# Conditioned transformer block: modulated RMS norm, masked attention, gated MLP

A Trainium2 kernel in raw Bass, and a series of changes to it. Each change is traced through the code, then its result is given.

The kernel runs 2048 tokens as 4 groups of 4 tiles of 128 rows, with weights split once into hi and lo parts and kept in SBUF. The Tensor engine does the projections, scores, transposes and MLP products; Scalar does squares, exponentials, SiLU and hi parts; Vector does lo parts, masking, normalising and residual adds; Pool builds k_diag, subtracts the row maxima, computes inverse roots and adds biases; Sync loads x and stores y. Attention of group g is interleaved with the MLP of group g - 1 in stage_x and stage_y, with the first and last groups peeled off a hardware loop. Buffers such as gate, ps_m and y are reused across tiles and groups. Hand-overs between engines use counting semaphores, with thresholds in the stages computed from the global tile, chunk or group index.

## The inputs

The reference program's inputs, by name, type and shape:

~~~text
x: float32 [32, 64, 256]
cond_1024: float32 [32, 256]
mask_BxS_ik0: int32 [32, 64]
L0_cond_norm_w: float32 [256]
L0_cond_scale_w: float32 [256, 256]
L0_cond_scale_b: float32 [256]
L0_cond_shift_w: float32 [256, 256]
L0_cond_shift_b: float32 [256]
L0_cond_qkv_w: float32 [768, 256]
L0_cond_proj_w: float32 [256, 256]
L0_cond_proj_b: float32 [256]
L0_cond_mlp_w1: float32 [2048, 256]
L0_cond_mlp_b1: float32 [2048]
L0_cond_mlp_w2: float32 [256, 1024]
L0_cond_mlp_b2: float32 [256]
~~~

## The kernel

This version passes the check below.

~~~python
from contextlib import ExitStack
import concourse.bass as bass
from concourse import mybir
F32 = mybir.dt.float32
F32R = mybir.dt.float32r
BF16 = mybir.dt.bfloat16
F16 = mybir.dt.float16
I32 = mybir.dt.int32
ALU = mybir.AluOpType
ACT = mybir.ActivationFunctionType
AX_X = mybir.AxisListType.X
P = 128
BATCH, SEQ, C = 32, 64, 256
HEADS = 16
D = C // HEADS
F = 4 * C
TILES = 4
GTOK = TILES * P
GROUPS = BATCH * SEQ // GTOK
BT = P // SEQ
BG = TILES * BT
NT = GROUPS * TILES
CK = C // P
HC = HEADS // CK
FJ = F // P
PAIRS = HEADS // 2
SCALE = float(D) ** -0.5
EPS = 1e-6
MASKED = -1.0e30
EXP_SHIFT = 9.7
VW = D + 1
WCH = 1024
QK_AT, V_AT = 0, CK * 2 * C
PR_AT = V_AT + CK * C
W1_AT = PR_AT + CK * C
W2_AT = W1_AT + CK * 2 * F
W_COLS = W2_AT + FJ * C
W_CHUNKS = W_COLS // WCH
SCALE_B, SHIFT_B, NORM_W, MLP_B1 = 0, CK, 2 * CK, 3 * CK
VEC_COLS = 3 * CK + 2 * FJ
def block_kernel(nc, x, cond_t, mask, weights, mod_w, vecs, rows, out):
    x_v = x.rearrange("(g t p) c -> g p t c", g=GROUPS, t=TILES)
    out_v = out.rearrange("(n p) c -> n p c", p=P)
    with ExitStack() as ctx:
        def sb(name, shape, dt=F32):
            return ctx.enter_context(nc.sbuf_tensor(name, shape, dt))
        def ps(name, shape):
            return ctx.enter_context(nc.psum_tensor(name, shape, F32))
        def sem(name):
            return ctx.enter_context(nc.semaphore(name))
        w_hi = sb("w_hi", [P, W_COLS], F32R)
        w_lo = sb("w_lo", [P, W_COLS], F32R)
        w_raw = sb("w_raw", [P, 2, WCH])
        vec = sb("vec", [P, VEC_COLS])
        proj_b = sb("proj_b", [P, C])
        mlp_b2 = sb("mlp_b2", [P, C])
        ident = sb("ident", [P, P])
        head_rows = sb("head_rows", [P, HC])
        exp_shift = sb("exp_shift", [P, 1])
        neg_half = sb("neg_half", [P, TILES])
        cond = sb("cond", [P, CK, BATCH])
        scale_w = sb("scale_w", [P, CK, BATCH])
        shift = sb("shift", [P, CK, BATCH])
        mask_add = sb("mask_add", [P, NT, SEQ])
        all_masked = sb("all_masked", [P, NT])
        score_mul = sb("score_mul", [P, NT])
        x_in = sb("x_in", [P, TILES, C])
        x_nrm = sb("x_nrm", [P, TILES, C])
        x_res = sb("x_res", [P, TILES, C])
        x_ssq = sb("x_ssq", [P, TILES])
        x_pow = sb("x_pow", [P, TILES])
        x_inv = sb("x_inv", [P, TILES])
        x1 = sb("x1", [P, TILES, C])
        x1_nrm = sb("x1_nrm", [P, TILES, C])
        x1_ssq = sb("x1_ssq", [P, TILES])
        x1_pow = sb("x1_pow", [P, TILES])
        x1_inv = sb("x1_inv", [P, TILES])
        y = sb("y", [P, TILES, C])
        h_full = sb("h_full", [P, CK, GTOK])
        h1_hi = sb("h1_hi", [P, CK, GTOK], F32R)
        h1_lo = sb("h1_lo", [P, CK, GTOK], F32R)
        h2_hi = sb("h2_hi", [P, CK, GTOK], F32R)
        h2_lo = sb("h2_lo", [P, CK, GTOK], F32R)
        q_t = sb("q_t", [P, CK, GTOK])
        k_t = sb("k_t", [P, CK, GTOK])
        k_diag = sb("k_diag", [P, 2, CK, BT, HC * SEQ])
        s_sb = sb("s_sb", [P, 2, HEADS * SEQ])
        s_max = sb("s_max", [P, 2, HEADS])
        p_hi = sb("p_hi", [P, PAIRS, P], F16)
        p_lo = sb("p_lo", [P, PAIRS, P], F16)
        v_part = sb("v_part", [P, 3, PAIRS, 2, D], BF16)
        v_rest = sb("v_rest", [P, C])
        v_diag = sb("v_diag", [P, 2, PAIRS, 3, BT, 2, VW], BF16)
        sum_inv = sb("sum_inv", [P, 2, HC])
        o_sb = sb("o_sb", [P, C])
        o_hi = sb("o_hi", [P, C], F32R)
        o_lo = sb("o_lo", [P, C], F32R)
        gate = sb("gate", [P, 2, GTOK])
        g_hi = sb("g_hi", [P, FJ, GTOK], F32R)
        g_lo = sb("g_lo", [P, FJ, GTOK], F32R)
        mask_raw = s_sb[:, 0, :].bitcast(I32).rearrange("p (n k) -> p n k", k=SEQ)
        mod_sb = s_sb[:, 1, :].rearrange("p (s k n) -> p s k n", s=2, k=CK)
        ps_s = ps("ps_s", [P, 2, 512])
        ps_p = ps("ps_p", [P, 2, 512])
        ps_c = ps("ps_c", [P, 2, 512])
        ps_m = ps("ps_m", [P, 2, 512])
        wqk = [w[:, QK_AT:V_AT].rearrange("p (k n) -> p k n", k=CK) for w in (w_hi, w_lo)]
        wv = [w[:, V_AT:PR_AT].rearrange("p (k n) -> p k n", k=CK) for w in (w_hi, w_lo)]
        wpr = [w[:, PR_AT:W1_AT].rearrange("p (k n) -> p k n", k=CK) for w in (w_hi, w_lo)]
        w1 = [w[:, W1_AT:W2_AT].rearrange("p (k n) -> p k n", k=CK) for w in (w_hi, w_lo)]
        w2 = [w[:, W2_AT:W_COLS].rearrange("p (j n) -> p j n", j=FJ) for w in (w_hi, w_lo)]
        h1, h2, o_t, g_t = (h1_hi, h1_lo), (h2_hi, h2_lo), (o_hi, o_lo), (g_hi, g_lo)
        PARTS = ((0, 0), (0, 1), (1, 0))
        vec_loaded, rows_loaded, cond_loaded = sem("vec_loaded"), sem("rows_loaded"), sem("cond_loaded")
        mask_loaded, mod_loaded = sem("mask_loaded"), sem("mod_loaded")
        w_loaded = [sem("w_loaded_even"), sem("w_loaded_odd")]
        w_hi_done, w_lo_done = sem("w_hi_done"), sem("w_lo_done")
        ident_ready, consts_ready = sem("ident_ready"), sem("consts_ready")
        vdiag_ready, mask_step, mod_step = sem("vdiag_ready"), sem("mask_step"), sem("mod_step")
        cond_silu, mod_done, heads_ready = sem("cond_silu"), sem("mod_done"), sem("heads_ready")
        x_loaded, x_squared, x_powed = sem("x_loaded"), sem("x_squared"), sem("x_powed")
        x_inverted, x_normed, x_biased = sem("x_inverted"), sem("x_normed"), sem("x_biased")
        xt_done, h1_scaled, h1_full = sem("xt_done"), sem("h1_scaled"), sem("h1_full")
        h1_hi_done, h1_lo_done = sem("h1_hi_done"), sem("h1_lo_done")
        k_done, k_copied, q_done, q_copied = sem("k_done"), sem("k_copied"), sem("q_done"), sem("q_copied")
        kdiag_built, s_done, s_masked = sem("kdiag_built"), sem("s_done"), sem("s_masked")
        max_done, max_subtracted, exp_done = sem("max_done"), sem("max_subtracted"), sem("exp_done")
        pt_done, p_hi_done, p_lo_done = sem("pt_done"), sem("p_hi_done"), sem("p_lo_done")
        v_done, v1_done, v_rest_done = sem("v_done"), sem("v1_done"), sem("v_rest_done")
        v2_done, v3_done, vdiag_built = sem("v2_done"), sem("v3_done"), sem("vdiag_built")
        pv_done, sum_inverted, o_done = sem("pv_done"), sem("sum_inverted"), sem("o_done")
        ot_done, o_hi_done, o_lo_done = sem("ot_done"), sem("o_hi_done"), sem("o_lo_done")
        proj_done, x1_done = sem("proj_done"), sem("x1_done")
        x1_squared, x1_powed, x1_inverted = sem("x1_squared"), sem("x1_powed"), sem("x1_inverted")
        x1_normed, y_biased = sem("x1_normed"), sem("y_biased")
        x1t_done, h2_scaled, h2_full = sem("x1t_done"), sem("h2_scaled"), sem("h2_full")
        h2_hi_done, h2_lo_done = sem("h2_hi_done"), sem("h2_lo_done")
        gate_done, up_done, silu_done = sem("gate_done"), sem("up_done"), sem("silu_done")
        g_done, g_hi_done, g_lo_done = sem("g_done"), sem("g_hi_done"), sem("g_lo_done")
        down_done, y_done, y_stored = sem("down_done"), sem("y_done"), sem("y_stored")
        block = ctx.enter_context(nc.Block())
        is0 = lambda g: isinstance(g, int) and g == 0
        @block.sync
        def _(sp):
            sp.dma_start(vec[:], vecs).then_inc(vec_loaded, 16)
            sp.dma_start(cond[:], cond_t).then_inc(cond_loaded, 16)
            def load_x(g):
                if not is0(g):
                    sp.wait_ge(x_normed, TILES * g)
                    sp.wait_ge(x_biased, TILES * g)
                src = x_v[g] if isinstance(g, int) else x_v[bass.ds(g, 1)].rearrange("a p t c -> (a p) t c")
                sp.dma_start(x_in[:], src).then_inc(x_loaded, 16)
            def load_w(s):
                if s >= 2:
                    sp.wait_ge(w_hi_done, s - 1)
                    sp.wait_ge(w_lo_done, s - 1)
                sp.dma_start(w_raw[:, s % 2, :], weights[:, s * WCH:(s + 1) * WCH]).then_inc(w_loaded[s % 2], 16)
            load_x(0)
            load_w(0)
            sp.dma_start(proj_b[:], rows[0:1, :].broadcast_to([P, C])).then_inc(rows_loaded, 16)
            sp.dma_start(mlp_b2[:], rows[1:2, :].broadcast_to([P, C])).then_inc(rows_loaded, 16)
            for s in range(1, W_CHUNKS):
                load_w(s)
            load_x(1)
            def store_y(g):
                for t in range(TILES):
                    n = TILES * g + t
                    sp.wait_ge(y_done, n + 1)
                    dst = out_v[n] if isinstance(n, int) else out_v[bass.ds(n, 1)].rearrange("a p c -> (a p) c")
                    sp.dma_start(dst, y[:, t, :]).then_inc(y_stored, 16)
            with sp.Fori(1, GROUPS - 1) as g:
                load_x(g + 1)
                store_y(g - 1)
            store_y(GROUPS - 2)
            store_y(GROUPS - 1)
            sp.wait_ge(y_stored, 16 * NT)
        @block.tensor
        def _(pe):
            def product(dst, lhs, rhs, lhs_at, rhs_at, n):
                for k in range(n):
                    for a, b in PARTS:
                        last = pe.matmul(dst, lhs[a][:, k, lhs_at], rhs[b][:, k, rhs_at],
                                         start=(k == 0 and (a, b) == PARTS[0]),
                                         stop=(k == n - 1 and (a, b) == PARTS[-1]))
                return last
            def modulation():
                pe.wait_ge(cond_silu, 1)
                pe.wait_ge(mod_loaded, 16)
                for s in range(2):
                    for m in range(CK):
                        for k in range(CK):
                            last = pe.matmul(ps_m[:, s, m * BATCH:(m + 1) * BATCH],
                                             mod_sb[:, s, k, m * P:(m + 1) * P], cond[:, k, :],
                                             start=(k == 0), stop=(k == CK - 1))
                    last.then_inc(mod_done, 1)
            def x_transposed(g):
                pe.wait_ge(x_normed, TILES * g + TILES)
                for c in range(CK):
                    if not is0(g):
                        pe.wait_ge(p_lo_done, 2 * TILES * g)
                    for t in range(TILES):
                        last = pe.transpose(ps_p[:, c, t * P:(t + 1) * P], x_nrm[:, t, c * P:(c + 1) * P], ident[:])
                    last.then_inc(xt_done, 1)
            def k_proj(g):
                pe.wait_ge(h1_lo_done, CK * g + CK)
                for c in range(CK):
                    if not is0(g):
                        pe.wait_ge(s_masked, 2 * TILES * g - 1 + c)
                    product(ps_s[:, c, :], wqk, h1, slice(C + c * P, C + (c + 1) * P), slice(0, GTOK), CK)\
                        .then_inc(k_done, 1)
            def q_proj(g):
                for c in range(CK):
                    pe.wait_ge(k_copied, CK * g + c + 1)
                    product(ps_s[:, c, :], wqk, h1, slice(c * P, (c + 1) * P), slice(0, GTOK), CK)\
                        .then_inc(q_done, 1)
            def v_proj(g, t):
                n = TILES * g + t
                if t == 0:
                    pe.wait_ge(h1_scaled, CK * g + CK)
                elif t == 1:
                    pe.wait_ge(v_rest_done, n)
                else:
                    pe.wait_ge(p_lo_done, 2 * (n - 2) + 1)
                product(ps_p[:, 0, 0:C], h1, wv, slice(t * P, (t + 1) * P), slice(0, C), CK).then_inc(v_done, 1)
            def scores(g, t):
                n = TILES * g + t
                pe.wait_ge(kdiag_built, n + 1)
                pe.wait_ge(q_copied, CK * g + CK)
                for c in range(CK):
                    if t > 0:
                        pe.wait_ge(s_masked, 2 * n - 1 + c)
                    for b in range(BT):
                        last = pe.matmul(ps_s[b * SEQ:(b + 1) * SEQ, c, :],
                                         q_t[:, c, t * P + b * SEQ:t * P + (b + 1) * SEQ],
                                         k_diag[:, t % 2, c, b, :], start=True, stop=True)
                    last.then_inc(s_done, 1)
            def p_transposed(g, t):
                n = TILES * g + t
                pe.wait_ge(exp_done, n + 1)
                pe.wait_ge(v_rest_done, TILES * g + min(t + 2, TILES))
                if t > 0:
                    pe.wait_ge(p_lo_done, 2 * n)
                for half in range(2):
                    for j in range(4):
                        at = (half * 4 + j) * P
                        last = pe.transpose(ps_p[:, half, j * P:(j + 1) * P], s_sb[:, t % 2, at:at + P], ident[:])
                    last.then_inc(pt_done, 1)
            def p_times_v(g, t):
                n = TILES * g + t
                pe.wait_ge(vdiag_built, 4 * n + 4)
                if t > 0:
                    pe.wait_ge(o_lo_done, n)
                    pe.wait_ge(x1_done, n)
                elif not is0(g):
                    pe.wait_ge(h2_scaled, CK * g)
                for half in range(2):
                    pe.wait_ge(p_lo_done, 2 * n + half + 1)
                    for j in range(4):
                        pair = half * 4 + j
                        dst = ps_c[:, half, 0:BT * 4 * 2 * VW]\
                            .rearrange("p (b j n) -> p b j n", b=BT, j=4)[:, :, j, :]
                        terms = [(p_hi, 0), (p_hi, 1), (p_hi, 2), (p_lo, 0), (p_lo, 1)]
                        for i, (part, v) in enumerate(terms):
                            last = pe.matmul(dst, part[:, pair, :],
                                             v_diag[:, t % 2, pair, v].rearrange("p b h n -> p b (h n)"),
                                             start=(i == 0), stop=(i == len(terms) - 1))
                last.then_inc(pv_done, 1)
            def o_transposed(g, t):
                pe.wait_ge(o_done, 2 * (TILES * g + t) + 2)
                for c in range(CK):
                    last = pe.transpose(ps_c[:, 0, c * P:(c + 1) * P], o_sb[:, c * P:(c + 1) * P], ident[:])
                last.then_inc(ot_done, 1)
            def projection(g, t):
                pe.wait_ge(o_lo_done, TILES * g + t + 1)
                o_v = [o[:, :].rearrange("p (k n) -> p k n", k=CK) for o in o_t]
                product(ps_c[:, 1, 0:C], o_v, wpr, slice(0, P), slice(0, C), CK).then_inc(proj_done, 1)
            def x1_transposed(g):
                pe.wait_ge(x1_normed, TILES * g + TILES)
                pe.wait_ge(o_lo_done, TILES * g + TILES)
                pe.wait_ge(x1_done, TILES * g + TILES)
                for c in range(CK):
                    for t in range(TILES):
                        last = pe.transpose(ps_c[:, c, t * P:(t + 1) * P], x1_nrm[:, t, c * P:(c + 1) * P], ident[:])
                    last.then_inc(x1t_done, 1)
            def mlp_gate(m, j):
                n = FJ * m + j
                if j == 0:
                    pe.wait_ge(h2_lo_done, CK * m + CK)
                    pe.wait_ge(y_done, TILES * m)
                else:
                    pe.wait_ge(silu_done, n)
                product(ps_m[:, 0, :], w1, h2, slice(j * P, (j + 1) * P), slice(0, GTOK), CK).then_inc(gate_done, 1)
            def mlp_up(m, j):
                n = FJ * m + j
                if j > 0:
                    pe.wait_ge(g_done, n)
                product(ps_m[:, 1, :], w1, h2, slice(F + j * P, F + (j + 1) * P), slice(0, GTOK), CK)\
                    .then_inc(up_done, 1)
            def mlp_down(m, t):
                n = TILES * m + t
                if t == 0:
                    pe.wait_ge(g_lo_done, FJ * m + FJ)
                elif t >= 2:
                    pe.wait_ge(y_done, n - 1)
                product(ps_m[:, t % 2, 0:C], g_t, w2, slice(t * P, (t + 1) * P), slice(0, C), FJ)\
                    .then_inc(down_done, 1)
            def stage_x(g, m):
                for t in range(TILES):
                    if m is not None:
                        mlp_gate(m, 2 * t)
                    p_transposed(g, t)
                    if m is not None:
                        mlp_up(m, 2 * t)
                        mlp_gate(m, 2 * t + 1)
                    p_times_v(g, t)
                    if m is not None:
                        mlp_up(m, 2 * t + 1)
                    o_transposed(g, t)
                    if t + 2 < TILES:
                        v_proj(g, t + 2)
                        scores(g, t + 2)
                    projection(g, t)
            def stage_y(g, m, more):
                if more:
                    x_transposed(g + 1)
                if m is not None:
                    mlp_down(m, 0)
                    mlp_down(m, 1)
                if more:
                    k_proj(g + 1)
                x1_transposed(g)
                if more:
                    q_proj(g + 1)
                if m is not None:
                    mlp_down(m, 2)
                if more:
                    v_proj(g + 1, 0)
                    scores(g + 1, 0)
                if m is not None:
                    mlp_down(m, 3)
                if more:
                    v_proj(g + 1, 1)
                    scores(g + 1, 1)
            pe.wait_ge(ident_ready, 2)
            modulation()
            x_transposed(0)
            pe.wait_ge(w_lo_done, 2)
            k_proj(0)
            q_proj(0)
            for t in range(2):
                v_proj(0, t)
                scores(0, t)
            pe.wait_ge(vdiag_ready, 1)
            stage_x(0, None)
            stage_y(0, None, True)
            pe.wait_ge(w_lo_done, W_CHUNKS)
            with pe.Fori(1, GROUPS - 1) as g:
                stage_x(g, g - 1)
                stage_y(g, g - 1, True)
            last = GROUPS - 1
            stage_x(last, last - 1)
            stage_y(last, last - 1, False)
            for j in range(FJ):
                mlp_gate(last, j)
                mlp_up(last, j)
            for t in range(TILES):
                mlp_down(last, t)
        @block.scalar
        def _(act):
            act.dma_start(mod_sb, mod_w).then_inc(mod_loaded, 16)
            for b in range(BT):
                src = mask.rearrange("(n b) k -> b n k", b=BT)[b:b + 1].broadcast_to([SEQ, NT, SEQ])
                act.dma_start(mask_raw[b * SEQ:(b + 1) * SEQ], src).then_inc(mask_loaded, 16)
            act.wait_ge(cond_loaded, 16)
            act.activation(cond[:], cond[:], ACT.Silu).then_inc(cond_silu, 1)
            def w_split_hi(s):
                act.wait_ge(w_loaded[s % 2], 16 * (s // 2 + 1))
                act.activation(w_hi[:, s * WCH:(s + 1) * WCH], w_raw[:, s % 2, :], ACT.Copy).then_inc(w_hi_done, 1)
            def x_squares(g):
                act.wait_ge(x_loaded, 16 * g + 16)
                if not is0(g):
                    act.wait_ge(xt_done, CK * g)
                    act.wait_ge(x_inverted, g)
                for t in range(TILES):
                    act.activation(x_nrm[:, t, :], x_in[:, t, :], ACT.Square, scale=1.0 / 16.0,
                                   accum_out=x_ssq[:, t:t + 1]).then_inc(x_squared, 1)
            def x_norms(g):
                act.wait_ge(x_inverted, g + 1)
                act.wait_ge(x_squared, TILES * g + TILES)
                for t in range(TILES):
                    act.activation(x_nrm[:, t, :], x_in[:, t, :], ACT.Copy, scale=x_inv[:, t:t + 1])\
                        .then_inc(x_normed, 1)
            def h1_parts(g):
                if not is0(g):
                    act.wait_ge(v_done, TILES * g)
                for c in range(CK):
                    act.wait_ge(h1_full, CK * g + c + 1)
                    act.activation(h1_hi[:, c, :], h_full[:, c, :], ACT.Copy).then_inc(h1_hi_done, 1)
            def h2_parts(g):
                if not is0(g):
                    act.wait_ge(up_done, FJ * g)
                for c in range(CK):
                    act.wait_ge(h2_full, CK * g + c + 1)
                    act.activation(h2_hi[:, c, :], h_full[:, c, :], ACT.Copy).then_inc(h2_hi_done, 1)
            def k_copy(g):
                if not is0(g):
                    act.wait_ge(kdiag_built, TILES * g)
                for c in range(CK):
                    act.wait_ge(k_done, CK * g + c + 1)
                    act.activation(k_t[:, c, :], ps_s[:, c, :], ACT.Copy).then_inc(k_copied, 1)
            def q_copy(g):
                if not is0(g):
                    act.wait_ge(s_done, 2 * TILES * g)
                for c in range(CK):
                    act.wait_ge(q_done, CK * g + c + 1)
                    act.activation(q_t[:, c, :], ps_s[:, c, :], ACT.Copy).then_inc(q_copied, 1)
            def v_first(g, t):
                n = TILES * g + t
                act.wait_ge(v_done, n + 1)
                if not is0(n):
                    act.wait_ge(vdiag_built, 4 * n)
                act.activation(v_part[:, 0].rearrange("p j h d -> p (j h d)"), ps_p[:, 0, 0:C], ACT.Copy)\
                    .then_inc(v1_done, 1)
            def exps(g, t):
                n = TILES * g + t
                act.wait_ge(max_subtracted, n + 1)
                act.activation(s_sb[:, t % 2, :], s_sb[:, t % 2, :], ACT.Exp, bias=exp_shift[:, 0:1])\
                    .then_inc(exp_done, 1)
            def p_first(g, t):
                n = TILES * g + t
                if not is0(n):
                    act.wait_ge(pv_done, n)
                for half in range(2):
                    act.wait_ge(pt_done, 2 * n + half + 1)
                    act.activation(p_hi[:, half * 4:half * 4 + 4, :].rearrange("p j q -> p (j q)"),
                                   ps_p[:, half, :], ACT.Copy).then_inc(p_hi_done, 1)
            def o_first(g, t):
                n = TILES * g + t
                act.wait_ge(ot_done, n + 1)
                if not is0(n):
                    act.wait_ge(proj_done, n)
                act.activation(o_hi[:], ps_c[:, 0, 0:C], ACT.Copy).then_inc(o_hi_done, 1)
            def x1_squares(g, t):
                n = TILES * g + t
                act.wait_ge(x1_done, n + 1)
                if not is0(g):
                    act.wait_ge(x1t_done, CK * g)
                act.activation(x1_nrm[:, t, :], x1[:, t, :], ACT.Square, scale=1.0 / 16.0,
                               accum_out=x1_ssq[:, t:t + 1]).then_inc(x1_squared, 1)
            def silu(m, j):
                n = FJ * m + j
                act.wait_ge(gate_done, n + 1)
                act.wait_ge(g_lo_done, FJ * m if j < 2 else n - 1)
                act.activation(gate[:, j % 2, :], ps_m[:, 0, :], ACT.Silu,
                               bias=vec[:, MLP_B1 + j:MLP_B1 + j + 1]).then_inc(silu_done, 1)
            def g_first(m, j):
                n = FJ * m + j
                act.wait_ge(g_done, n + 1)
                if j == 0:
                    act.wait_ge(down_done, TILES * m)
                act.activation(g_hi[:, j, :], gate[:, j % 2, :], ACT.Copy).then_inc(g_hi_done, 1)
            def stage_x(g, m, more):
                for t in range(TILES):
                    if m is not None:
                        silu(m, 2 * t)
                    p_first(g, t)
                    if m is not None:
                        g_first(m, 2 * t)
                        silu(m, 2 * t + 1)
                    if more and t == 2:
                        x_squares(g + 1)
                    if more and t == 3:
                        x_norms(g + 1)
                    if m is not None:
                        g_first(m, 2 * t + 1)
                    if t + 1 < TILES:
                        exps(g, t + 1)
                    o_first(g, t)
                    if t + 2 < TILES:
                        v_first(g, t + 2)
                    x1_squares(g, t)
                    if m is None:
                        for s in range(2 + 2 * t, min(4 + 2 * t, W_CHUNKS)):
                            w_split_hi(s)
            def stage_y(g, more):
                if more:
                    h1_parts(g + 1)
                    k_copy(g + 1)
                    q_copy(g + 1)
                    h2_parts(g)
                    v_first(g + 1, 0)
                    exps(g + 1, 0)
                    v_first(g + 1, 1)
                else:
                    h2_parts(g)
            x_squares(0)
            x_norms(0)
            w_split_hi(0)
            w_split_hi(1)
            h1_parts(0)
            k_copy(0)
            q_copy(0)
            v_first(0, 0)
            act.wait_ge(consts_ready, 2)
            exps(0, 0)
            v_first(0, 1)
            stage_x(0, None, True)
            stage_y(0, True)
            with act.Fori(1, GROUPS - 1) as g:
                stage_x(g, g - 1, True)
                stage_y(g, True)
            last = GROUPS - 1
            stage_x(last, last - 1, False)
            stage_y(last, False)
            for j in range(FJ):
                silu(last, j)
                g_first(last, j)
        @block.gpsimd
        def _(pool):
            pool.memset(ident[:], 0.0).then_inc(ident_ready, 1)
            pool.memset(neg_half[:], -0.5).then_inc(consts_ready, 1)
            pool.memset(exp_shift[:], EXP_SHIFT).then_inc(consts_ready, 1)
            pool.wait_ge(ident_ready, 1)
            pool.affine_select(out=ident[:], in_=ident[:], compare_op=ALU.not_equal, fill=1.0, base=0,
                               pattern=[[-1, P]], channel_multiplier=1).then_inc(ident_ready, 1)
            def x_inverse(g):
                pool.wait_ge(x_inverted, g)
                pool.wait_ge(x_squared, TILES * g + TILES)
                pool.tensor_tensor(x_pow[:], x_ssq[:], neg_half[:], ALU.pow).then_inc(x_powed, 1)
            def x_bias(g):
                pool.wait_ge(x_loaded, 16 * g + 16)
                if not is0(g):
                    pool.wait_ge(x1_done, TILES * g)
                for t in range(TILES):
                    pool.tensor_tensor(x_res[:, t, :], x_in[:, t, :], proj_b[:], ALU.add).then_inc(x_biased, 1)
            def k_diagonal(g, t):
                n = TILES * g + t
                pool.wait_ge(k_copied, CK * g + CK)
                if isinstance(n, int) and n < 2:
                    pass
                else:
                    pool.wait_ge(s_done, 2 * n - 2)
                for c in range(CK):
                    dst = k_diag[:, t % 2, c].rearrange("p b (h k) -> p b h k", h=HC)
                    src = k_t[:, c, t * P:(t + 1) * P].rearrange("p (b k) -> p b k", b=BT)\
                        .unsqueeze(2).broadcast_to([P, BT, HC, SEQ])
                    of_head = head_rows[:].unsqueeze(1).unsqueeze(3).broadcast_to([P, BT, HC, SEQ])
                    last = pool.tensor_tensor(dst, src, of_head, ALU.mult)
                last.then_inc(kdiag_built, 1)
            def subtract_max(g, t):
                n = TILES * g + t
                pool.wait_ge(max_done, n + 1)
                s_v = s_sb[:, t % 2, :].rearrange("p (h k) -> p h k", h=HEADS)
                pool.tensor_tensor(s_v, s_v, s_max[:, t % 2, :].unsqueeze(2).broadcast_to([P, HEADS, SEQ]),
                                   ALU.subtract).then_inc(max_subtracted, 1)
            def x1_inverse(g, t):
                n = TILES * g + t
                pool.wait_ge(x1_squared, n + 1)
                if not is0(g):
                    pool.wait_ge(x1_inverted, n - TILES + 1)
                pool.tensor_tensor(x1_pow[:, t:t + 1], x1_ssq[:, t:t + 1], neg_half[:, t:t + 1], ALU.pow)\
                    .then_inc(x1_powed, 1)
            def y_bias(g, t):
                n = TILES * g + t
                pool.wait_ge(x1_done, n + 1)
                pool.wait_ge(y_stored, 16 * TILES * g)
                pool.tensor_tensor(y[:, t, :], x1[:, t, :], mlp_b2[:], ALU.add).then_inc(y_biased, 1)
            def stage_x(g, more):
                for t in range(TILES):
                    if more and t == 3:
                        x_inverse(g + 1)
                    if t + 1 < TILES:
                        subtract_max(g, t + 1)
                    if t > 0:
                        x1_inverse(g, t - 1)
                    if not is0(g):
                        y_bias(g - 1, t)
                    if t + 2 < TILES:
                        k_diagonal(g, t + 2)
                x1_inverse(g, TILES - 1)
            def stage_y(g, more):
                if more:
                    k_diagonal(g + 1, 0)
                    k_diagonal(g + 1, 1)
                    x_bias(g + 1)
                    subtract_max(g + 1, 0)
            pool.wait_ge(consts_ready, 1)
            x_inverse(0)
            pool.wait_ge(heads_ready, 1)
            k_diagonal(0, 0)
            k_diagonal(0, 1)
            pool.wait_ge(rows_loaded, 32)
            x_bias(0)
            subtract_max(0, 0)
            stage_x(0, True)
            stage_y(0, True)
            with pool.Fori(1, GROUPS - 1) as g:
                stage_x(g, True)
                stage_y(g, True)
            last = GROUPS - 1
            stage_x(last, False)
            for t in range(TILES):
                y_bias(last, t)
        @block.vector
        def _(dve):
            dve.memset(v_diag[:], 0.0).then_inc(mask_step, 1)
            dve.wait_ge(ident_ready, 2)
            dve.tensor_reduce(head_rows[:], ident[:].rearrange("p (h d) -> p h d", d=D), AX_X, ALU.add)\
                .then_inc(heads_ready, 1)
            dve.wait_ge(mask_step, 1)
            for hp in range(2):
                for b in range(BT):
                    last = dve.memset(v_diag[hp * SEQ:(hp + 1) * SEQ, :, :, 0, b, hp, D], 1.0)
            last.then_inc(vdiag_ready, 1)
            dve.wait_ge(mask_loaded, 16 * BT)
            dve.tensor_scalar(mask_add[:], mask_raw, 0, None, ALU.is_equal).then_inc(mask_step, 1)
            dve.wait_ge(mask_step, 2)
            dve.tensor_reduce(all_masked[:], mask_add[:], AX_X, ALU.min).then_inc(mask_step, 1)
            dve.wait_ge(mask_step, 3)
            dve.tensor_scalar(score_mul[:], all_masked[:], -SCALE, SCALE, ALU.mult, ALU.add).then_inc(mask_step, 1)
            dve.tensor_tensor(mask_add[:], mask_add[:], all_masked[:].unsqueeze(2).broadcast_to([P, NT, SEQ]),
                              ALU.subtract).then_inc(mask_step, 1)
            dve.wait_ge(mask_step, 5)
            dve.tensor_scalar(mask_add[:], mask_add[:], MASKED, None, ALU.mult).then_inc(mask_step, 1)
            def w_split_lo(s):
                dve.wait_ge(w_hi_done, s + 1)
                cols = slice(s * WCH, (s + 1) * WCH)
                dve.tensor_tensor(w_lo[:, cols], w_raw[:, s % 2, :], w_hi[:, cols].bitcast(F32), ALU.subtract)\
                    .then_inc(w_lo_done, 1)
            def modulation():
                dve.wait_ge(vec_loaded, 16)
                dve.wait_ge(mod_done, 2)
                for m in range(CK):
                    cols = slice(m * BATCH, (m + 1) * BATCH)
                    dve.tensor_scalar(scale_w[:, m, :], ps_m[:, 0, cols], vec[:, SCALE_B + m:SCALE_B + m + 1], 1.0,
                                      ALU.add, ALU.add).then_inc(mod_step, 1)
                    dve.tensor_scalar(shift[:, m, :], ps_m[:, 1, cols], vec[:, SHIFT_B + m:SHIFT_B + m + 1], None,
                                      ALU.add).then_inc(mod_step, 1)
                dve.wait_ge(mod_step, 2 * CK)
                dve.tensor_scalar(scale_w[:], scale_w[:], 0.1, 10.0, ALU.max, ALU.min).then_inc(mod_step, 1)
                dve.wait_ge(mod_step, 2 * CK + 1)
                for m in range(CK):
                    dve.tensor_scalar(scale_w[:, m, :], scale_w[:, m, :], vec[:, NORM_W + m:NORM_W + m + 1], None,
                                      ALU.mult).then_inc(mod_step, 1)
                dve.wait_ge(mod_step, 3 * CK + 1)
            def by_seq(table, g, c):
                return table[:, c, bass.ds(BG * g, BG)].unsqueeze(2).broadcast_to([P, BG, SEQ])
            def adaln(g, src, src_done, scaled, full, hi, hi_done, lo, lo_done):
                seqs = lambda ap: ap.rearrange("p (b k) -> p b k", b=BG)
                for c in range(CK):
                    dve.wait_ge(src_done, CK * g + c + 1)
                    dve.tensor_tensor(seqs(h_full[:, c, :]), seqs(src[:, c, :]), by_seq(scale_w, g, c), ALU.mult)\
                        .then_inc(scaled, 1)
                for c in range(CK):
                    dve.wait_ge(scaled, CK * g + c + 1)
                    dve.tensor_tensor(seqs(h_full[:, c, :]), seqs(h_full[:, c, :]), by_seq(shift, g, c), ALU.add)\
                        .then_inc(full, 1)
                for c in range(CK):
                    dve.wait_ge(hi_done, CK * g + c + 1)
                    dve.tensor_tensor(lo[:, c, :], h_full[:, c, :], hi[:, c, :].bitcast(F32), ALU.subtract)\
                        .then_inc(lo_done, 1)
            def adaln1(g):
                if isinstance(g, int) and g < 2:
                    pass
                else:
                    dve.wait_ge(h2_lo_done, CK * (g - 1))
                adaln(g, ps_p, xt_done, h1_scaled, h1_full, h1_hi, h1_hi_done, h1_lo, h1_lo_done)
            def adaln2(g, more):
                if more:
                    dve.wait_ge(h1_lo_done, CK * (g + 2))
                adaln(g, ps_c, x1t_done, h2_scaled, h2_full, h2_hi, h2_hi_done, h2_lo, h2_lo_done)
            def v_rests(g, t):
                n = TILES * g + t
                flat = lambda i: v_part[:, i].rearrange("p j h d -> p (j h d)")
                dve.wait_ge(v1_done, n + 1)
                if not is0(n):
                    dve.wait_ge(v3_done, n)
                dve.tensor_tensor(v_rest[:], ps_p[:, 0, 0:C], flat(0), ALU.subtract).then_inc(v_rest_done, 1)
                dve.wait_ge(v_rest_done, n + 1)
                dve.tensor_copy(flat(1), v_rest[:]).then_inc(v2_done, 1)
                dve.wait_ge(v2_done, n + 1)
                dve.tensor_tensor(flat(2), v_rest[:], flat(1), ALU.subtract).then_inc(v3_done, 1)
                dve.wait_ge(v3_done, n + 1)
                if isinstance(n, int) and n < 2:
                    pass
                else:
                    dve.wait_ge(pv_done, n - 1)
                for b in range(BT):
                    for hp in range(2):
                        dve.tensor_copy(v_diag[hp * SEQ:(hp + 1) * SEQ, t % 2, :, :, b, hp, 0:D],
                                        v_part[b * SEQ:(b + 1) * SEQ, :, :, hp, :].rearrange("p i j d -> p j i d"))\
                            .then_inc(vdiag_built, 1)
            def mask_and_max(g, t):
                n = TILES * g + t
                if isinstance(n, int) and n < 2:
                    pass
                else:
                    dve.wait_ge(pt_done, 2 * n - 2)
                heads = lambda ap: ap.rearrange("p (h k) -> p h k", k=SEQ)
                for c in range(CK):
                    dve.wait_ge(s_done, 2 * n + c + 1)
                    dve.scalar_tensor_tensor(out=heads(s_sb[:, t % 2, c * 512:(c + 1) * 512]),
                                             in0=heads(ps_s[:, c, :]), scalar=score_mul[:, bass.ds(n, 1)],
                                             in1=mask_add[:, bass.ds(n, 1), :].broadcast_to([P, HC, SEQ]),
                                             op0=ALU.mult, op1=ALU.add).then_inc(s_masked, 1)
                dve.wait_ge(s_masked, 2 * n + 2)
                dve.tensor_reduce(s_max[:, t % 2, :], heads(s_sb[:, t % 2, :]), AX_X, ALU.max).then_inc(max_done, 1)
            def p_second(g, t):
                n = TILES * g + t
                if not is0(n):
                    dve.wait_ge(pv_done, n)
                for half in range(2):
                    dve.wait_ge(p_hi_done, 2 * n + half + 1)
                    js = slice(half * 4, half * 4 + 4)
                    dve.tensor_tensor(p_lo[:, js, :].rearrange("p j q -> p (j q)"), ps_p[:, half, :],
                                      p_hi[:, js, :].rearrange("p j q -> p (j q)"), ALU.subtract)\
                        .then_inc(p_lo_done, 1)
            def normalise_o(g, t):
                n = TILES * g + t
                dve.wait_ge(pv_done, n + 1)
                if not is0(n):
                    dve.wait_ge(ot_done, n)
                pv = [ps_c[b * SEQ:(b + 1) * SEQ, :, b * HC * VW:(b + 1) * HC * VW]
                      .rearrange("p c (h d) -> p c h d", d=VW) for b in range(BT)]
                for b in range(BT):
                    dve.reciprocal(sum_inv[b * SEQ:(b + 1) * SEQ], pv[b][:, :, :, D]).then_inc(sum_inverted, 1)
                for b in range(BT):
                    dve.wait_ge(sum_inverted, 2 * n + b + 1)
                    rows_ = slice(b * SEQ, (b + 1) * SEQ)
                    dve.tensor_tensor(o_sb[rows_, :].rearrange("p (c h d) -> p c h d", c=CK, h=HC), pv[b][:, :, :, 0:D],
                                      sum_inv[rows_].unsqueeze(3).broadcast_to([SEQ, CK, HC, D]), ALU.mult)\
                        .then_inc(o_done, 1)
            def o_second(g, t):
                n = TILES * g + t
                dve.wait_ge(o_hi_done, n + 1)
                dve.tensor_tensor(o_lo[:], ps_c[:, 0, 0:C], o_hi[:].bitcast(F32), ALU.subtract)\
                    .then_inc(o_lo_done, 1)
            def x1_add(g, t):
                n = TILES * g + t
                dve.wait_ge(proj_done, n + 1)
                dve.wait_ge(x_biased, n + 1)
                if not is0(g):
                    dve.wait_ge(y_biased, n - TILES + 1)
                dve.tensor_tensor(x1[:, t, :], ps_c[:, 1, 0:C], x_res[:, t, :], ALU.add).then_inc(x1_done, 1)
            def x_clamp(g):
                if not is0(g):
                    dve.wait_ge(x_normed, TILES * g)
                dve.wait_ge(x_powed, g + 1)
                dve.tensor_scalar(x_inv[:], x_pow[:], 1.0 / EPS, None, ALU.min).then_inc(x_inverted, 1)
            def x1_norm(g, t):
                dve.wait_ge(x1_powed, TILES * g + t + 1)
                dve.tensor_scalar(x1_inv[:, t:t + 1], x1_pow[:, t:t + 1], 1.0 / EPS, None, ALU.min)\
                    .then_inc(x1_inverted, 1)
                dve.wait_ge(x1_inverted, TILES * g + t + 1)
                dve.tensor_scalar(x1_nrm[:, t, :], x1[:, t, :], x1_inv[:, t:t + 1], None, ALU.mult)\
                    .then_inc(x1_normed, 1)
            def gated(m, j):
                n = FJ * m + j
                dve.wait_ge(up_done, n + 1)
                dve.wait_ge(silu_done, n + 1)
                dve.scalar_tensor_tensor(out=gate[:, j % 2, :], in0=ps_m[:, 1, :],
                                         scalar=vec[:, MLP_B1 + FJ + j:MLP_B1 + FJ + j + 1], in1=gate[:, j % 2, :],
                                         op0=ALU.add, op1=ALU.mult).then_inc(g_done, 1)
            def g_second(m, j):
                dve.wait_ge(g_hi_done, FJ * m + j + 1)
                dve.tensor_tensor(g_lo[:, j, :], gate[:, j % 2, :], g_hi[:, j, :].bitcast(F32), ALU.subtract)\
                    .then_inc(g_lo_done, 1)
            def y_add(m, t):
                n = TILES * m + t
                dve.wait_ge(down_done, n + 1)
                dve.wait_ge(y_biased, n + 1)
                dve.tensor_tensor(y[:, t, :], ps_m[:, t % 2, 0:C], y[:, t, :], ALU.add).then_inc(y_done, 1)
            def stage_x(g, m, more):
                for t in range(TILES):
                    p_second(g, t)
                    if m is not None:
                        gated(m, 2 * t)
                        g_second(m, 2 * t)
                    if t > 0:
                        x1_norm(g, t - 1)
                    if more and t == 3:
                        x_clamp(g + 1)
                    normalise_o(g, t)
                    if m is not None:
                        gated(m, 2 * t + 1)
                    o_second(g, t)
                    if m is not None:
                        g_second(m, 2 * t + 1)
                    if t + 2 < TILES:
                        v_rests(g, t + 2)
                        mask_and_max(g, t + 2)
                    x1_add(g, t)
                    if m is None:
                        for s in range(2 + 2 * t, min(4 + 2 * t, W_CHUNKS)):
                            w_split_lo(s)
            def stage_y(g, m, more):
                if more:
                    adaln1(g + 1)
                x1_norm(g, TILES - 1)
                if m is not None:
                    y_add(m, 0)
                    y_add(m, 1)
                adaln2(g, more)
                if m is not None:
                    y_add(m, 2)
                if more:
                    v_rests(g + 1, 0)
                    mask_and_max(g + 1, 0)
                if m is not None:
                    y_add(m, 3)
                if more:
                    v_rests(g + 1, 1)
                    mask_and_max(g + 1, 1)
            x_clamp(0)
            modulation()
            w_split_lo(0)
            adaln1(0)
            w_split_lo(1)
            dve.wait_ge(mask_step, 6)
            for t in range(2):
                v_rests(0, t)
                mask_and_max(0, t)
            stage_x(0, None, True)
            stage_y(0, None, True)
            with dve.Fori(1, GROUPS - 1) as g:
                stage_x(g, g - 1, True)
                stage_y(g, g - 1, True)
            last = GROUPS - 1
            stage_x(last, last - 1, False)
            stage_y(last, last - 1, False)
            for j in range(FJ):
                gated(last, j)
                g_second(last, j)
            for t in range(TILES):
                y_add(last, t)
def kernel(x, cond_1024, mask_BxS_ik0, L0_cond_norm_w, L0_cond_scale_w, L0_cond_scale_b, L0_cond_shift_w,
           L0_cond_shift_b, L0_cond_qkv_w, L0_cond_proj_w, L0_cond_proj_b, L0_cond_mlp_w1, L0_cond_mlp_b1,
           L0_cond_mlp_w2, L0_cond_mlp_b2):
    import numpy as np
    import concourse.bacc as bacc
    from concourse.bass_utils import run_bass_kernel_spmd
    def by_input(w):
        w = np.asarray(w)
        return w.T.reshape(-1, P, w.shape[0]).transpose(1, 0, 2).reshape(P, -1)
    def columns(v):
        return np.asarray(v).reshape(-1, P).T
    qkv = np.asarray(L0_cond_qkv_w)
    arrays = {
        "x": np.asarray(x).reshape(BATCH * SEQ, C),
        "cond_t": np.asarray(cond_1024).T.reshape(CK, P, BATCH).transpose(1, 0, 2),
        "mask": np.asarray(mask_BxS_ik0),
        "weights": np.concatenate([by_input(qkv[:2 * C]), by_input(qkv[2 * C:]), by_input(L0_cond_proj_w),
                                   by_input(L0_cond_mlp_w1), by_input(L0_cond_mlp_w2)], axis=1),
        "mod_w": np.stack([by_input(L0_cond_scale_w), by_input(L0_cond_shift_w)], axis=1).reshape(P, 2, CK, C),
        "vecs": np.concatenate([columns(v) for v in (L0_cond_scale_b, L0_cond_shift_b, L0_cond_norm_w,
                                                     L0_cond_mlp_b1)], axis=1),
        "rows": np.stack([np.asarray(L0_cond_proj_b), np.asarray(L0_cond_mlp_b2)]),
    }
    nc = bacc.Bacc("TRN2", target_bir_lowering=False, num_devices=1)
    args = {}
    for name, a in arrays.items():
        arrays[name] = np.ascontiguousarray(a)
        args[name] = nc.dram_tensor(name, a.shape, mybir.dt.from_np(a.dtype), kind="ExternalInput").ap()
    args["out"] = nc.dram_tensor("out", (BATCH * SEQ, C), F32, kind="ExternalOutput").ap()
    block_kernel(nc, **args)
    r = run_bass_kernel_spmd(nc, [arrays], core_ids=[0])
    return r.results[0]["out"].reshape(BATCH, SEQ, C)
~~~

## The check

Each version is built for the chip and then run in the instruction-level simulator with its race detector on. The run must end, and the outputs must be finite and agree with the reference within bounds. A version can fail by a data race (a PSUM bank conflict among them), a semaphore race, a deadlock, NaN or inf, wrong values, a read of memory that it has not written, or a refusal by the build. The simulator fills memory that was never written with NaN and refuses most reads of bytes that still belong to an earlier tile.

## Change 1, to the kernel above

~~~diff
--- before.py
+++ after.py
@@ -557,18 +557,20 @@
                 n = TILES * g + t
                 pool.wait_ge(x1_squared, n + 1)
                 if not is0(g):
-                    pool.wait_ge(x1_inverted, n - TILES + 1)
+                    pool.wait_ge(x1_normed, n - TILES + 1)
                 pool.tensor_tensor(x1_pow[:, t:t + 1], x1_ssq[:, t:t + 1], neg_half[:, t:t + 1], ALU.pow)\
                     .then_inc(x1_powed, 1)
+                pool.wait_ge(x1_powed, n + 1)
+                pool.tensor_scalar(x1_inv[:, t:t + 1], x1_pow[:, t:t + 1], 1.0 / EPS, None, ALU.min)\
+                    .then_inc(x1_inverted, 1)
             def y_bias(g, t):
                 n = TILES * g + t
                 pool.wait_ge(x1_done, n + 1)
-                pool.wait_ge(y_stored, 16 * TILES * g)
+                if not is0(g):
+                    pool.wait_ge(y_stored, 16 * (n - TILES + 1))
                 pool.tensor_tensor(y[:, t, :], x1[:, t, :], mlp_b2[:], ALU.add).then_inc(y_biased, 1)
             def stage_x(g, more):
                 for t in range(TILES):
-                    if more and t == 3:
-                        x_inverse(g + 1)
                     if t + 1 < TILES:
                         subtract_max(g, t + 1)
                     if t > 0:
@@ -577,6 +579,8 @@
                         y_bias(g - 1, t)
                     if t + 2 < TILES:
                         k_diagonal(g, t + 2)
+                    if more and t == 3:
+                        x_inverse(g + 1)
                 x1_inverse(g, TILES - 1)
             def stage_y(g, more):
                 if more:
~~~

The change has Pool's x1_inverse clamp x1_pow into x1_inv and increment x1_inverted, makes y_bias wait per tile on y_stored, and moves x_inverse later in stage_x. Two things are to be checked: whether every write of x1_inv and every x1_inverted count is ordered against x1_norm on the Vector engine, and whether each y_stored threshold proves that y_bias's own slice of y has been stored.

Pool's added `pool.tensor_scalar(x1_inv[:, t:t + 1], x1_pow[:, t:t + 1], 1.0 / EPS, None, ALU.min)` runs once x1_powed reaches n + 1. Vector's x1_norm is untouched: it waits for `x1_powed, TILES * g + t + 1`, the same count, and writes the same column. At g = 0, t = 0 both wait for x1_powed at 1, which proves only the pow. Neither waits for the other's write, so two engines write x1_inv column 0 unordered: a data race at the first tile.

x1_inverted now gains two per tile. The two writes carry one value, but from tile 1 on, 2n old counts can satisfy `dve.wait_ge(x1_inverted, TILES * g + t + 1)`, so x1_norm can use a stale column on a chip.

store_y issues four stores on y_stored without waiting between completions. y_bias(1, 0) accepts 16, which parts of several stores can make up, so slice 0 is unproved. That second fault first arises in stage_x(2), after the x1_inv conflict in stage_x(0).

Verdict: it fails with a data race.

Result: the version failed with a data race.

~~~text
RaceCondition: Single-core race (core 0)
WRITE(x1_inv) without proper synchronization with prior op WRITE(x1_inv) which is Pool instruction #25, but this WRITE is only synchronized with Pool instructions through #24.
Prior Instruction I-2594 :  PL TensorScalarPtr wait:S[x1_powed]>=1 out=[dt.float32@x1_inv_set:[[4, 128], [1, 1]]] in=[dt.float32@x1_pow_set:[[4, 128], [1, 1]], 1000000] op0=AluOpType.min reverse0=False op1=AluOpType.bypass reverse1=False apply_transpose=False is_tensor_scalar_addr=False is_scalar_tensor_tensor=False is_tensor_tensor_scan=False negate_second_output=False  update:S[x1_inverted]++1
[cut]
~~~

## Change 2, to the kernel above

~~~diff
--- before.py
+++ after.py
@@ -137,7 +137,9 @@
         h2_hi_done, h2_lo_done = sem("h2_hi_done"), sem("h2_lo_done")
         gate_done, up_done, silu_done = sem("gate_done"), sem("up_done"), sem("silu_done")
         g_done, g_hi_done, g_lo_done = sem("g_done"), sem("g_hi_done"), sem("g_lo_done")
-        down_done, y_done, y_stored = sem("down_done"), sem("y_done"), sem("y_stored")
+        down_done = sem("down_done")
+        ps_m_read = sem("ps_m_read")
+        y_free = sem("y_free")
         block = ctx.enter_context(nc.Block())
         is0 = lambda g: isinstance(g, int) and g == 0
         @block.sync
@@ -158,22 +160,22 @@
             load_x(0)
             load_w(0)
             sp.dma_start(proj_b[:], rows[0:1, :].broadcast_to([P, C])).then_inc(rows_loaded, 16)
-            sp.dma_start(mlp_b2[:], rows[1:2, :].broadcast_to([P, C])).then_inc(rows_loaded, 16)
+            sp.dma_start(mlp_b2[:], rows[1:2, :].broadcast_to([P, C])).then_inc(y_free, 16)
             for s in range(1, W_CHUNKS):
                 load_w(s)
             load_x(1)
             def store_y(g):
                 for t in range(TILES):
                     n = TILES * g + t
-                    sp.wait_ge(y_done, n + 1)
+                    sp.wait_ge(ps_m_read, n + 2)
                     dst = out_v[n] if isinstance(n, int) else out_v[bass.ds(n, 1)].rearrange("a p c -> (a p) c")
-                    sp.dma_start(dst, y[:, t, :]).then_inc(y_stored, 16)
+                    sp.dma_start(dst, y[:, t, :]).then_inc(y_free, 16)
             with sp.Fori(1, GROUPS - 1) as g:
                 load_x(g + 1)
                 store_y(g - 1)
             store_y(GROUPS - 2)
             store_y(GROUPS - 1)
-            sp.wait_ge(y_stored, 16 * NT)
+            sp.wait_ge(y_free, 16 * NT + 16)
         @block.tensor
         def _(pe):
             def product(dst, lhs, rhs, lhs_at, rhs_at, n):
@@ -286,7 +288,7 @@
                 n = FJ * m + j
                 if j == 0:
                     pe.wait_ge(h2_lo_done, CK * m + CK)
-                    pe.wait_ge(y_done, TILES * m)
+                    pe.wait_ge(ps_m_read, TILES * m + 1)
                 else:
                     pe.wait_ge(silu_done, n)
                 product(ps_m[:, 0, :], w1, h2, slice(j * P, (j + 1) * P), slice(0, GTOK), CK).then_inc(gate_done, 1)
@@ -301,7 +303,7 @@
                 if t == 0:
                     pe.wait_ge(g_lo_done, FJ * m + FJ)
                 elif t >= 2:
-                    pe.wait_ge(y_done, n - 1)
+                    pe.wait_ge(ps_m_read, n)
                 product(ps_m[:, t % 2, 0:C], g_t, w2, slice(t * P, (t + 1) * P), slice(0, C), FJ)\
                     .then_inc(down_done, 1)
             def stage_x(g, m):
@@ -450,7 +452,8 @@
             def silu(m, j):
                 n = FJ * m + j
                 act.wait_ge(gate_done, n + 1)
-                act.wait_ge(g_lo_done, FJ * m if j < 2 else n - 1)
+                if j >= 2:
+                    act.wait_ge(g_lo_done, n - 1)
                 act.activation(gate[:, j % 2, :], ps_m[:, 0, :], ACT.Silu,
                                bias=vec[:, MLP_B1 + j:MLP_B1 + j + 1]).then_inc(silu_done, 1)
             def g_first(m, j):
@@ -524,7 +527,8 @@
             pool.affine_select(out=ident[:], in_=ident[:], compare_op=ALU.not_equal, fill=1.0, base=0,
                                pattern=[[-1, P]], channel_multiplier=1).then_inc(ident_ready, 1)
             def x_inverse(g):
-                pool.wait_ge(x_inverted, g)
+                if not is0(g):
+                    pool.wait_ge(x_inverted, g)
                 pool.wait_ge(x_squared, TILES * g + TILES)
                 pool.tensor_tensor(x_pow[:], x_ssq[:], neg_half[:], ALU.pow).then_inc(x_powed, 1)
             def x_bias(g):
@@ -563,7 +567,7 @@
             def y_bias(g, t):
                 n = TILES * g + t
                 pool.wait_ge(x1_done, n + 1)
-                pool.wait_ge(y_stored, 16 * TILES * g)
+                pool.wait_ge(y_free, 16 * TILES * g + 16)
                 pool.tensor_tensor(y[:, t, :], x1[:, t, :], mlp_b2[:], ALU.add).then_inc(y_biased, 1)
             def stage_x(g, more):
                 for t in range(TILES):
@@ -589,7 +593,7 @@
             pool.wait_ge(heads_ready, 1)
             k_diagonal(0, 0)
             k_diagonal(0, 1)
-            pool.wait_ge(rows_loaded, 32)
+            pool.wait_ge(rows_loaded, 16)
             x_bias(0)
             subtract_max(0, 0)
             stage_x(0, True)
@@ -641,8 +645,9 @@
                 dve.wait_ge(mod_step, 2 * CK + 1)
                 for m in range(CK):
                     dve.tensor_scalar(scale_w[:, m, :], scale_w[:, m, :], vec[:, NORM_W + m:NORM_W + m + 1], None,
-                                      ALU.mult).then_inc(mod_step, 1)
-                dve.wait_ge(mod_step, 3 * CK + 1)
+                                      ALU.mult).then_inc(ps_m_read if m == 0 else mod_step, 1)
+                dve.wait_ge(ps_m_read, 1)
+                dve.wait_ge(mod_step, 2 * CK + 2)
             def by_seq(table, g, c):
                 return table[:, c, bass.ds(BG * g, BG)].unsqueeze(2).broadcast_to([P, BG, SEQ])
             def adaln(g, src, src_done, scaled, full, hi, hi_done, lo, lo_done):
@@ -769,7 +774,7 @@
                 n = TILES * m + t
                 dve.wait_ge(down_done, n + 1)
                 dve.wait_ge(y_biased, n + 1)
-                dve.tensor_tensor(y[:, t, :], ps_m[:, t % 2, 0:C], y[:, t, :], ALU.add).then_inc(y_done, 1)
+                dve.tensor_tensor(y[:, t, :], ps_m[:, t % 2, 0:C], y[:, t, :], ALU.add).then_inc(ps_m_read, 1)
             def stage_x(g, m, more):
                 for t in range(TILES):
                     p_second(g, t)
~~~

The change replaces y_done with ps_m_read and y_stored with y_free, each starting with one setup increment, and drops waits from silu and x_inverse. Two things are to be checked: whether silu at j < 2 writes gate only after g_second's last reads of it, and whether each shifted ps_m_read and y_free threshold is reached only when the ps_m reads or DMAs it stands for are complete.

silu(m, 0) waits for gate_done at 8m + 1, given by mlp_gate(m, 0) after `pe.wait_ge(ps_m_read, TILES * m + 1)`. That count includes y_add(m - 1, 3), which waited for down_done at 4m; mlp_down of m - 1 began after g_lo_done reached 8m. So all eight g_second reads of gate are over, for both slots. At m = 0 there is no earlier reader.

The setup increment of ps_m_read follows waits for mod_step at 4 and then 5, so modulation's four ps_m reads are complete, and `dve.wait_ge(ps_m_read, 1)` puts it before every y_add. Vector alone increments it: n + 2 means y_add n is done, and n in mlp_down means y_add n - 2, the last reader of that bank, is done.

y_free gets 16 from mlp_b2 and 16 per store. y_bias(g, 0) needs 64g + 16, and store 4g needs y_add(g, 0), which needs that y_bias, so no later store can fill the count. rows_loaded now has one load, 16. x_inverse(0) dropped a wait for 0.

Verdict: it passes the check.

Result: the version passed the check.

## Change 3, on top of change 2

~~~diff
--- before.py
+++ after.py
@@ -459,8 +459,6 @@
             def g_first(m, j):
                 n = FJ * m + j
                 act.wait_ge(g_done, n + 1)
-                if j == 0:
-                    act.wait_ge(down_done, TILES * m)
                 act.activation(g_hi[:, j, :], gate[:, j % 2, :], ACT.Copy).then_inc(g_hi_done, 1)
             def stage_x(g, m, more):
                 for t in range(TILES):
~~~

The change removes the wait on down_done that g_first made at j == 0 before writing g_hi. Two things are to be checked: whether g_done, through gated, mlp_up and the ps_m_read wait in mlp_gate, puts g_first after mlp_down's last reads of g_hi, and whether g_second's writes to g_lo are still ordered after mlp_down's reads of g_lo.

mlp_down(m - 1, 0) to (m - 1, 3) read all of g_hi and g_lo. g_first(m, 0) waits for g_done at 8m + 1, which gated(m, 0) gives after up_done at 8m + 1. mlp_up(m, 0) follows mlp_gate(m, 0) on the Tensor engine, and that one first passes `pe.wait_ge(ps_m_read, TILES * m + 1)`. The count is one setup increment plus 4m y_adds, so y_add(m - 1, 3) is complete, and it waited for down_done at 4m. The Trainium skill's page "TensorE: Matmul & The Clock Gate" states that matmuls complete in program order, so the last increment covers all four products. The write of g_hi therefore follows every read; for m = 0 the removed threshold was 0 and no earlier read exists.

g_second reads g_hi too, but mlp_down(m - 1, 0) started only at g_lo_done 8m, after all eight. g_second(m, j) writes g_lo after g_hi_done at 8m + j + 1, which g_first gives behind the same chain. Its writes therefore follow mlp_down's reads of g_lo.

Verdict: it passes the check.

Result: the version passed the check.

## Change 4, to the kernel above

~~~diff
--- before.py
+++ after.py
@@ -55,7 +55,7 @@
         proj_b = sb("proj_b", [P, C])
         mlp_b2 = sb("mlp_b2", [P, C])
         ident = sb("ident", [P, P])
-        head_rows = sb("head_rows", [P, HC])
+        parity = sb("parity", [P, 2])
         exp_shift = sb("exp_shift", [P, 1])
         neg_half = sb("neg_half", [P, TILES])
         cond = sb("cond", [P, CK, BATCH])
@@ -113,11 +113,10 @@
         PARTS = ((0, 0), (0, 1), (1, 0))
         vec_loaded, rows_loaded, cond_loaded = sem("vec_loaded"), sem("rows_loaded"), sem("cond_loaded")
         mask_loaded, mod_loaded = sem("mask_loaded"), sem("mod_loaded")
-        w_loaded = [sem("w_loaded_even"), sem("w_loaded_odd")]
-        w_hi_done, w_lo_done = sem("w_hi_done"), sem("w_lo_done")
-        ident_ready, consts_ready = sem("ident_ready"), sem("consts_ready")
+        w_loaded, w_hi_done, w_lo_done = sem("w_loaded"), sem("w_hi_done"), sem("w_lo_done")
+        ident_ready, consts_ready, kdiag_zeroed = sem("ident_ready"), sem("consts_ready"), sem("kdiag_zeroed")
         vdiag_ready, mask_step, mod_step = sem("vdiag_ready"), sem("mask_step"), sem("mod_step")
-        cond_silu, mod_done, heads_ready = sem("cond_silu"), sem("mod_done"), sem("heads_ready")
+        cond_silu, mod_done, parity_ready = sem("cond_silu"), sem("mod_done"), sem("parity_ready")
         x_loaded, x_squared, x_powed = sem("x_loaded"), sem("x_squared"), sem("x_powed")
         x_inverted, x_normed, x_biased = sem("x_inverted"), sem("x_normed"), sem("x_biased")
         xt_done, h1_scaled, h1_full = sem("xt_done"), sem("h1_scaled"), sem("h1_full")
@@ -154,7 +153,7 @@
                 if s >= 2:
                     sp.wait_ge(w_hi_done, s - 1)
                     sp.wait_ge(w_lo_done, s - 1)
-                sp.dma_start(w_raw[:, s % 2, :], weights[:, s * WCH:(s + 1) * WCH]).then_inc(w_loaded[s % 2], 16)
+                sp.dma_start(w_raw[:, s % 2, :], weights[:, s * WCH:(s + 1) * WCH]).then_inc(w_loaded, 16)
             load_x(0)
             load_w(0)
             sp.dma_start(proj_b[:], rows[0:1, :].broadcast_to([P, C])).then_inc(rows_loaded, 16)
@@ -374,7 +373,7 @@
             act.wait_ge(cond_loaded, 16)
             act.activation(cond[:], cond[:], ACT.Silu).then_inc(cond_silu, 1)
             def w_split_hi(s):
-                act.wait_ge(w_loaded[s % 2], 16 * (s // 2 + 1))
+                act.wait_ge(w_loaded, 16 * (s + 1))
                 act.activation(w_hi[:, s * WCH:(s + 1) * WCH], w_raw[:, s % 2, :], ACT.Copy).then_inc(w_hi_done, 1)
             def x_squares(g):
                 act.wait_ge(x_loaded, 16 * g + 16)
@@ -541,11 +540,14 @@
                 else:
                     pool.wait_ge(s_done, 2 * n - 2)
                 for c in range(CK):
-                    dst = k_diag[:, t % 2, c].rearrange("p b (h k) -> p b h k", h=HC)
-                    src = k_t[:, c, t * P:(t + 1) * P].rearrange("p (b k) -> p b k", b=BT)\
-                        .unsqueeze(2).broadcast_to([P, BT, HC, SEQ])
-                    of_head = head_rows[:].unsqueeze(1).unsqueeze(3).broadcast_to([P, BT, HC, SEQ])
-                    last = pool.tensor_tensor(dst, src, of_head, ALU.mult)
+                    for r in range(4):
+                        rows_ = slice(32 * r, 32 * r + 32)
+                        dst = k_diag[rows_, t % 2, c, :, 2 * r * SEQ:(2 * r + 2) * SEQ]\
+                            .rearrange("p b (h k) -> p b h k", h=2)
+                        src = k_t[rows_, c, t * P:(t + 1) * P].rearrange("p (b k) -> p b k", b=BT)\
+                            .unsqueeze(2).broadcast_to([32, BT, 2, SEQ])
+                        sel = parity[rows_, :].unsqueeze(1).unsqueeze(3).broadcast_to([32, BT, 2, SEQ])
+                        last = pool.tensor_tensor(dst, src, sel, ALU.mult)
                 last.then_inc(kdiag_built, 1)
             def subtract_max(g, t):
                 n = TILES * g + t
@@ -586,7 +588,8 @@
                     subtract_max(g + 1, 0)
             pool.wait_ge(consts_ready, 1)
             x_inverse(0)
-            pool.wait_ge(heads_ready, 1)
+            pool.wait_ge(parity_ready, 1)
+            pool.wait_ge(kdiag_zeroed, 1)
             k_diagonal(0, 0)
             k_diagonal(0, 1)
             pool.wait_ge(rows_loaded, 32)
@@ -603,10 +606,11 @@
                 y_bias(last, t)
         @block.vector
         def _(dve):
+            dve.memset(k_diag[:], 0.0).then_inc(kdiag_zeroed, 1)
             dve.memset(v_diag[:], 0.0).then_inc(mask_step, 1)
             dve.wait_ge(ident_ready, 2)
-            dve.tensor_reduce(head_rows[:], ident[:].rearrange("p (h d) -> p h d", d=D), AX_X, ALU.add)\
-                .then_inc(heads_ready, 1)
+            ident_v = ident[:].rearrange("p (u h d) -> p h u d", h=2, d=D)
+            dve.tensor_reduce(parity[:], ident_v, mybir.AxisListType.XY, ALU.add).then_inc(parity_ready, 1)
             dve.wait_ge(mask_step, 1)
             for hp in range(2):
                 for b in range(BT):
~~~

The change zeroes k_diag once and has k_diagonal write only the diagonal blocks using parity, and it replaces the two w_loaded semaphores with one. Two things are to be checked: whether w_loaded at 16 * (s + 1) proves that chunk s has fully landed in w_raw, and whether parity and the 32-row slices put every head's k_t rows in the right k_diag columns.

load_w waits only when `s >= 2`, so Sync issues chunk 0 and then, after the two row loads, chunk 1 with nothing waiting for chunk 0 to land. Both loads now add 16 to w_loaded. w_split_hi(0) waits for `w_loaded, 16 * (s + 1)`, which is 16. The Trainium skill's page "DMA: Bandwidth & Descriptors" says each participating DMA engine adds its own +1 and that a later transfer's early engines can fill an earlier one's count. Eight engines finished with both chunks give 16 while the other eight still owe their part of chunk 0. The wait therefore does not identify chunk 0: this is a semaphore race, and on a chip w_hi could be made from stale w_raw.

parity[p, h] sums ident over u and d, so it is 1 exactly when (p // 16) % 2 equals h. Rows 32r to 32r + 31 hold heads 2r and 2r + 1, and the slice starts at column 2r * SEQ, so each head meets its own 64 columns. The rest stays zero from the memset behind kdiag_zeroed. The failure is at w_loaded.

Verdict: it fails with a semaphore race.

Result: the version failed with a semaphore race.

~~~text
SemaphoreRace: Activation (I-2046) waits for semaphore $105 w_loaded >= 16, which can be met by SP (I-55) (incremented it to 16) and also by SP (I-58) (incremented it to 32): on hardware the wait may pass after either.
~~~

## Change 5, on top of change 2

~~~diff
--- before.py
+++ after.py
@@ -452,8 +452,7 @@
             def silu(m, j):
                 n = FJ * m + j
                 act.wait_ge(gate_done, n + 1)
-                if j >= 2:
-                    act.wait_ge(g_lo_done, n - 1)
+                act.wait_ge(g_lo_done, FJ * m if j < 2 else n - 1)
                 act.activation(gate[:, j % 2, :], ps_m[:, 0, :], ACT.Silu,
                                bias=vec[:, MLP_B1 + j:MLP_B1 + j + 1]).then_inc(silu_done, 1)
             def g_first(m, j):
~~~

The change makes silu wait on g_lo_done for every j, with threshold FJ * m at j < 2 and n - 1 otherwise. Two things are to be checked: whether g_lo_done can reach FJ * m without depending on the silu that waits for it, and whether the thresholds cover g_second's last read of the gate slot being overwritten, for every m including 0.

g_lo_done is incremented once per g_second, and 8m is the count left by g_second(m - 1, 7). That instruction waits for g_hi_done at 8m, given by g_first(m - 1, 7), which the Scalar engine issues before silu(m, 0). For j >= 2 the threshold 8m + j - 1 ends with g_second(m, j - 2), which needs g_first(m, j - 2), again earlier on Scalar than silu(m, j). On Vector that g_second stands before gated(m, j), the first Vector instruction that waits on silu_done for this silu. No threshold depends on the silu that waits for it.

gate has two slots chosen by `j % 2`. Before silu n the slot was last read by g_first n - 2 and g_second n - 2, and g_second runs after g_first's g_hi_done. A count of n - 1 means g_second 0 to n - 2 are complete. For j < 2 the last readers are g_second 8m - 2 and 8m - 1, and 8m covers both. At m = 0 the threshold is 0 and the slots have no earlier reader. In the last group m = 3 the value is 24, reached with group 2's eighth g_second.

Verdict: it passes the check.

Result: the version passed the check.

## Change 6, to the kernel above

~~~diff
--- before.py
+++ after.py
@@ -456,8 +456,6 @@
             def g_first(m, j):
                 n = FJ * m + j
                 act.wait_ge(g_done, n + 1)
-                if j == 0:
-                    act.wait_ge(down_done, TILES * m)
                 act.activation(g_hi[:, j, :], gate[:, j % 2, :], ACT.Copy).then_inc(g_hi_done, 1)
             def stage_x(g, m, more):
                 for t in range(TILES):
~~~

The change removes g_first's wait on down_done at j == 0, leaving g_done as its only wait. Two things are to be checked: whether g_done, through gated, mlp_up and the y_done wait in mlp_gate, puts g_first after mlp_down's last reads of g_hi, and whether g_second's writes to g_lo are still ordered after mlp_down's reads of g_lo.

g_first(m, 0) writes g_hi[:, 0, :], which mlp_down(m - 1, 0) to (m - 1, 3) read. Its remaining wait is g_done at 8m + 1, from gated(m, 0), which waits for up_done at 8m + 1. mlp_up(m, 0) stands behind mlp_gate(m, 0) on the Tensor engine, and mlp_gate at j == 0 passes `pe.wait_ge(y_done, TILES * m)`. A count of 4m means y_add(m - 1, 3) is complete, and that y_add waited for down_done at 4m. Matmuls start and complete in program order, so all four products have read g_hi by then. At m = 0 the removed threshold was 0, with nothing read before. For j > 0, g_first needs a larger g_done, which lies further along the same chain.

g_second(m, j) writes g_lo[:, j, :] after g_hi_done at 8m + j + 1, and that increment comes from the g_first just ordered. Vector itself also passed down_done at 4m in y_add(m - 1, 3), before gated(m, 0) and g_second(m, 0) in its program. The reads of g_lo by mlp_down are therefore over before any new write.

Verdict: it passes the check.

Result: the version passed the check.
